# A change to a kernel

A Trainium2 kernel in raw Bass. Each change is traced through the code before it is run; then its result is given, and at the end why.

## The inputs

From the reference program:

~~~python
kernel_name = 'mk_seq_postln_d1_jaxref_r8_4b2c8f'
~~~

The reference program's inputs, by name, type and shape:

~~~text
L0_attn_hidden: float32 [4, 1024, 128]
L0_attn_norm1_w: float32 [128]
L0_attn_norm2_w: float32 [128]
L0_attn_g_wq: float32 [128, 128]
L0_attn_g_kv_down: float32 [128, 32]
L0_attn_g_k_up: float32 [32, 32]
L0_attn_g_v_up: float32 [32, 32]
L0_attn_g_wo: float32 [128, 128]
L0_attn_l_wq: float32 [128, 128]
L0_attn_l_wk: float32 [128, 32]
L0_attn_l_wv: float32 [128, 32]
L0_attn_l_wo: float32 [128, 128]
L0_ffn_sg_w: float32 [256, 128]
L0_ffn_su_w: float32 [256, 128]
L0_ffn_sd_w: float32 [128, 256]
L0_ffn_router_w: float32 [8, 128]
L0_ffn_routing_bias: float32 [8]
L0_ffn_wg: float32 [8, 256, 128]
L0_ffn_wu: float32 [8, 256, 128]
L0_ffn_wd: float32 [8, 128, 256]
~~~

## The kernel

This version passes the check below. Parts that the changes do not touch are left out, as marked.

~~~python
import math
from contextlib import ExitStack
import concourse.bass as bass
from concourse import mybir
F32 = mybir.dt.float32
U32 = mybir.dt.uint32
F16 = mybir.dt.float16
ALU = mybir.AluOpType
ACT = mybir.ActivationFunctionType
AX = mybir.AxisListType
P = 128
D = 128
# ... lines 13 to 19 left out
TILES = B * TPB
WINDOW = 32
CT = 4
CN = CT * P
CHUNKS = TILES // CT
# ... lines 25 to 28 left out
EXPERTS = 8
FF = 256
# ... lines 31 to 37 left out
BANK = 512
def nth(steps, name):
    return steps.index(name) + 1
LAYERS = 2
SLOT_COLS = 2 * BANK
RING_SLOTS = 2
PROB_SLOTS = 6
# ... lines 45 to 62 left out
SHARES = 3
FINAL = SHARES - 1
SHARE_CHUNKS = (4, 2, 2)
SHARE_TILES = tuple(CT * n for n in SHARE_CHUNKS)
TILES_SO_FAR = tuple(sum(SHARE_TILES[:n + 1]) for n in range(SHARES))
SHARE_FIRST = (0,) + TILES_SO_FAR[:-1]
POSITIONS = 2 * TILES + EXPERTS
# ... lines 70 to 137 left out
FILLED = {0: (1, 0), 1: (1, 1), 3: (2, 0)}
FILL_PAIRS = [c * CT // 2 + pair for c in FILLED for pair in range(CT // 2)]
# ... lines 140 to 144 left out
class Steps:
    def __init__(self, engine, steps, semaphore, value):
        self.engine, self.steps, self.semaphore, self.value = engine, steps, semaphore, value
    def __call__(self, name, instruction, *operands):
        before = self.value(nth(self.steps, name) - 1)
        if not isinstance(before, int) or before:
            self.engine.wait_ge(self.semaphore, before)
        instruction(*operands).then_inc(self.semaphore, 1)
def picked(part, name):
    return nth(P_DVE[part], name)
# ... lines 155 to 167 left out
def choose(dve, st, v, part, p_dve, ranked, stage):
    step = Steps(dve, P_DVE[part], p_dve, lambda n: n)
# ... lines 170 to 174 left out
    prob, is_, place, pick1, others, pick2, picks, slot = (
        v[n][:, 0:tiles, :] for n in ("prob", "is_", "place", "pick1", "others", "pick2", "picks", "slot"))
    top1, first, top2, total, slot1, slot2 = (
# ... lines 178 to 180 left out
    index, marked, table, base = st["index"], st["marked"], st["table"], v["base"]
# ... lines 182 to 214 left out
        step("earlier", dve.tensor_copy, slot, ranked[0])
    if stage == "scan":
        for n, shift in enumerate(SHIFTS[part]):
# ... lines 218 to 249 left out
        for n, shift in enumerate(END_SHIFTS[part]):
# ... lines 251 to 263 left out
        step("place", dve.scalar_tensor_tensor, block, block, start[:, 0:1], st["numbers"][:, 0:positions], ALU.add, ALU.add)
# ... lines 265 to 286 left out
    order, step, local = [], FIRST_STEP, iter((1, b, qt) for b in range(B) for qt in range(TPB))
# ... lines 288 to 312 left out
def attention_layers(nc, st):
    x, ident, ident_half, band = (st[k] for k in ("x", "ident", "ident_half", "band"))
# ... lines 315 to 322 left out
    for n, (tile, kt, pair, step) in enumerate(order):
# ... lines 324 to 330 left out
    for when, _, _, tile, _ in weighed_in:
# ... lines 332 to 365 left out
    before = {}
    for q in sorted(range(QTILES), key=first_weighed.get):
        before[q] = next((p for p in sorted(range(QTILES), key=first_weighed.get, reverse=True)
                          if bank_of[p] == bank_of[q] and first_weighed[p] < first_weighed[q]), None)
# ... lines 370 to 378 left out
        return PREPARE_SMALL if chunk in SMALL else PREPARE_FIRST if chunk == (0, 0, CT) else PREPARE_LOCAL if chunk[0] else PREPARE
# ... lines 380 to 384 left out
        for chunk, start in zip(CHUNK_ORDER, starts):
# ... lines 386 to 417 left out
    for chunk, start in zip(CHUNK_ORDER, starts):
# ... lines 419 to 428 left out
    for first, entries in ((starts[-1], FILL), (slot_step[N - LAST_LOCALS], FILL_END)):
# ... lines 430 to 435 left out
    with ExitStack() as ctx:
        def sb(name, shape, dt=F32):
            return ctx.enter_context(nc.sbuf_tensor(name, shape, dt))
        def ps(name, shape, dt=F32):
            return ctx.enter_context(nc.psum_tensor(name, shape, dt))
        def sem(name):
            return ctx.enter_context(nc.semaphore(name))
        def two(name, shape, dt=F32):
# ... lines 444 to 454 left out
        def scores_at(n, at_col, width):
            first = n % RING_SLOTS * SLOT_COLS + at_col
            return ps_s[:, first:first + width]
        def probs_at(n, at_col, width):
            first = n % PROB_SLOTS * SLOT_COLS + at_col
# ... lines 460 to 484 left out
        fill_gates, fill_silus, fill_ups, fill_hiddens, fill_downs, fill_moves, fill_adds = (
            sem(n) for n in ("fill_gates", "fill_silus", "fill_ups", "fill_hiddens", "fill_downs", "fill_moves", "fill_adds"))
        by_head = pairs[:].rearrange("p t s g i d -> p (t s g) i d")
        scored, exped, shut, banded, weighed = (sem(n) for n in ("scored", "exped", "shut", "banded", "weighed"))
        sums_turned, inverses, heads_ready, heads_turned, y_ready, added = (
            sem(n) for n in ("sums_turned", "inverses", "heads_ready", "heads_turned", "y_ready", "added"))
        squared, summed, logged, inverted = (sem(n) for n in ("squared", "summed", "logged", "inverted"))
        xn_ready, xt_turned, xt_ready, projected, rope, roped_ready = (
            sem(n) for n in ("xn_ready", "xt_turned", "xt_ready", "projected", "rope", "roped_ready"))
        head_squared, head_logged, head_inverted, norm, split, paired, turned, parts_out = (
            sem(n) for n in ("head_squared", "head_logged", "head_inverted", "norm", "split", "paired",
                             "turned", "parts_out"))
        values_out, keys_out = (sem(n) for n in ("values_out", "keys_out"))
        rows_cleared = sem("rows_cleared")
        r_loaded, r_dve, r_powered, r_turned, r_moved, r_logits, route_made = (
            sem(n) for n in ("r_loaded", "r_dve", "r_powered", "r_turned", "r_moved", "r_logits",
                             "route_made"))
        p_dve, p_exped, p_ranked = (st[n] for n in ("p_dve", "p_exped", "p_ranked"))
# ... lines 503 to 505 left out
        values_zeroed, blocks_zeroed, values_cleared, band_made, cleared = (
            sem(n) for n in ("values_zeroed", "blocks_zeroed", "values_cleared", "band_made", "cleared"))
# ... lines 508 to 531 left out
        def fill_tokens(n):
            first = FILL_PAIRS[n] * 2 % CT
# ... lines 534 to 569 left out
        def _(sp):
# ... lines 571 to 573 left out
            for name in ("weights", "w_router", "bias", "constants", "ids"):
                source = st["expert_ins"][name]
                sp.dma_start(st[name][:], source if len(source.shape) > 1 else source.partition_broadcast(P)
# ... lines 577 to 608 left out
        def _(pool):
            newest, sent = [], [0] * FINAL
# ... lines 611 to 624 left out
            def scale(chunk, k):
# ... lines 626 to 628 left out
                pool.tensor_tensor(xn[:, 0:n, :], x[:, tiles_of(chunk), :], rstd[:, 0:n].unsqueeze(2).to_broadcast([P, n, D]),
# ... lines 630 to 652 left out
            def spread_keys(chunk, k):
# ... lines 654 to 658 left out
                for part in range(FINAL):
# ... lines 660 to 681 left out
            def repeat_band():
# ... lines 683 to 689 left out
                repeat(band, BANK, half_band[:], 2 * REP, 2 * KEYS)
# ... lines 691 to 704 left out
            def make_route():
                pool.memset(half[:], -0.5).then_inc(route_made, 1)
                pool.memset(st["ones"][:], 1.0).then_inc(route_made, 1)
                pool.memset(st["earlier"][:], 1.0).then_inc(route_made, 1)
# ... lines 709 to 716 left out
                pool.affine_select(out=st["earlier"][:], in_=st["earlier"][:], compare_op=ALU.is_gt, fill=0.0, base=0,
                                   pattern=[[1, P]], channel_multiplier=-1).then_inc(route_made, 1)
                pool.wait_ge(route_made, ROUTE_MADE)
            def route_power(chunk, k):
                pool.wait_ge(r_dve, route_value(k, "var_eps"))
                pool.tensor_tensor(r_rstd[:], r_rstd[:], half[:, 0:CT], ALU.pow).then_inc(r_powered, 1)
                issued(r_powered, k + 1)
            def send(chunk, k, i):
                part = chosen_after[k]
                if i == 0:
                    pool.wait_ge(rows_cleared, 16 * ROWS_CLEARED)
                    pool.wait_ge(route_made, ROUTE_MADE)
                    pool.wait_ge(p_dve[part], picked(part, "index2"))
                    pool.wait_ge(r_dve, route_value(k, TOKEN))
                t, n = SHARE_FIRST[part] + i // 2, i % 2
                pool.indirect_dma_start(
                    st["x_rows"], bass.IndirectOffsetOnAxis(ap=st["index"][:, t, n:n + 1], axis=0), st["marked"][:, t, :], None
# ... lines 734 to 744 left out
            def fill_added(n):
                pool.wait_ge(fill_moves, n + 1)
                if not n:
                    pool.wait_ge(st["dispatched"][0], 16 * 2 * SHARE_TILES[0])
# ... lines 749 to 769 left out
        def _(act):
# ... lines 771 to 783 left out
            def zero(to, semaphore):
                act.activation(to.rearrange("p (n d) -> p n d", d=P), ident[:].unsqueeze(1).to_broadcast([P, to.shape[1] // P, P]),
# ... lines 786 to 801 left out
            def route_move(chunk, k):
                act.wait_ge(r_turned, k + 1)
                if k in FILLED:
                    act.wait_ge(weighed, batch_weighed(0, FILLED[k][0]))
# ... lines 806 to 812 left out
            def fill_gated(n):
# ... lines 814 to 818 left out
                act.activation(fill_gated_to[n % FILL_BUFFERS], of[:, 0:BANK], ACT.Silu).then_inc(fill_silus, 1)
                act.activation(fill_up_to[n % FILL_BUFFERS], of[:, BANK:], ACT.Copy).then_inc(fill_ups, 1)
# ... lines 821 to 829 left out
        def _(dve):
# ... lines 831 to 839 left out
            def sum_squares(chunk, k):
# ... lines 841 to 844 left out
                dve.tensor_scalar(mean[:, of], mean[:, of], 1.0 / D, RMS_EPS, ALU.mult, ALU.add).then_inc(summed, 1)
# ... lines 846 to 914 left out
            def move_parts(chunk, k, j):
# ... lines 916 to 925 left out
                first, width = (c + 2 * j) * P, min(2, size_of(chunk) - 2 * j) * P
                dve.tensor_copy(qs[b % QUERY_BATCHES][:, :, first:first + width], side_parts(chunk, j)[:, :, 0:width]).then_inc(parts_out, 1)
# ... lines 928 to 966 left out
            def route_step(k):
                return Steps(dve, R_STEPS, r_dve, lambda n, k=k: k * len(R_STEPS) + n)
# ... lines 969 to 974 left out
            def route_stats(chunk, k):
                for t in range(CT):
                    route_step(k)(f"stats{t}", dve.bn_stats, r_stats[:, t, :], x[:, tiles_of(chunk).start + t, :])
            def route_moments(chunk, k):
                for t in range(CT):
                    route_step(k)(f"moments{t}", dve.bn_aggr, r_moments[:, t, :], r_stats[:, t, :])
                route_step(k)("var_eps", dve.tensor_scalar, r_rstd[:], r_moments[:, :, 1], LN_EPS, None, ALU.add)
# ... lines 982 to 987 left out
            def route_bias(chunk, k):
# ... lines 989 to 992 left out
                first = k * CT - SHARE_FIRST[part]
                route_step(k)("logit", dve.tensor_tensor, choice["logits"][part][:, first:first + CT, :], side_logits(chunk),
                              st["bias"][:].unsqueeze(1).to_broadcast([P, CT, EXPERTS]), ALU.add)
            def choose_stage(chunk, k, stage):
# ... lines 997 to 1003 left out
                choose(dve, st, choice, part, p_dve[part], ranked, stage)
# ... lines 1005 to 1010 left out
        def _(pe):
            side_free = [None] * SIDES
            open_tiles = []
            def warm(*place):
                products, bank = WARM.get(place, (0, None))
# ... lines 1016 to 1025 left out
            def turn_tokens(chunk, k):
# ... lines 1027 to 1029 left out
                for t in range(size_of(chunk)):
                    last = pe.transpose(side_tokens(chunk)[:, t * P:(t + 1) * P], xn[:, t, :], ident[:])
# ... lines 1032 to 1059 left out
            def route_turn(chunk, k):
# ... lines 1061 to 1063 left out
                for t in range(CT):
                    last = pe.transpose(side_route(chunk)[:, t * P:(t + 1) * P], x[:, tiles_of(chunk).start + t, :], ident[:])
# ... lines 1066 to 1075 left out
            def choose_rank(chunk, k):
# ... lines 1077 to 1079 left out
                picks = choice["picks"][:, 0:SHARE_TILES[part], :]
                pe.wait_ge(p_dve[part], picked(part, "picks"))
                take_side(bank_for[chunk, "choose_rank"], p_dve[part], picked(part, "earlier"))
                pe.matmul(side_ranks(chunk)[:, 0], st["earlier"][:], picks, start=True, stop=True)
                pe.matmul(side_ranks(chunk)[:, 1], st["ones"][:], picks, start=True, stop=True).then_inc(p_ranked[part], 1)
            def score(n):
# ... lines 1086 to 1096 left out
                if layer:
                    blocks = key_blocks(qt)
                    for m, (kb, at_query, width, at_col) in enumerate(blocks):
                        first = qt * P + at_query
                        last = pe.matmul(scores_at(n, at_col, REP * width).rearrange("p (r q) -> p r q", r=REP),
                                         kd[b % 2][:, kb, :], qs[b % QUERY_BATCHES][:, :, first:first + width], start=True,
# ... lines 1103 to 1105 left out
                for j in range(2):
                    g = 2 * pair + j
                    rows = slice(g * KEYS, (g + 1) * KEYS)
                    last = pe.matmul(scores_at(n, j * BANK, BANK).rearrange("p (r q) -> p r q", r=REP),
# ... lines 1110 to 1112 left out
            def weigh(w):
# ... lines 1114 to 1147 left out
                for g in range(GROUPS):
                    last = pe.matmul(bank[g * VW:(g + 1) * VW, :, :], va[b % VALUE_BATCHES][:, kt, g, :],
                                     probs_at(n + g // 2, g % 2 * BANK, BANK).rearrange("p (r q) -> p r q", q=P),
# ... lines 1151 to 1166 left out
            def fill_down(n):
# ... lines 1168 to 1173 left out
                for t in range(2):
                    for f in range(2):
                        at_col = 2 * FF + f * D
                        last = pe.matmul(fill_sums(n)[:, t, :], hidden[:, f, t, :], weights[:, at_col:at_col + D], start=f == 0,
# ... lines 1178 to 1191 left out
PAIRS = POSITIONS // 2
# ... lines 1193 to 1196 left out
SHARED_FIRST = [8, 9, 10, 11]
SHARED_LAST = [j for j in range(TILES // 2) if j not in SHARED_FIRST + FILL_PAIRS]
SEQUENCE = ([("shared", j) for j in SHARED_FIRST] + [("routed", m) for m in range(PAIRS)] + [("shared", j) for j in SHARED_LAST])
ROUTED_AT = {m: n for n, (kind, m) in enumerate(SEQUENCE) if kind == "routed"}
SHARED_AT = {j: n for n, (kind, j) in enumerate(SEQUENCE) if kind == "shared"}
MARKED_AT = {ROUTED_AT[m] + 2: m // GROUP for m in range(0, PAIRS, GROUP)}
LATE_BEGIN = 0
LATE_MOMENTS = 2
LATE_SHIFT = 4
LATE_TOKENS = {5: (0, 2), 6: (2, 5), 7: (5, 8)}
LATE_TURNS = (8, 9)
LOGITS_AT = 10
LATE_EXP_AT = 10
FINAL_SENDS = 9
# ... lines 1211 to 1221 stand in the diff
STEPS = range(0, len(SEQUENCE) + 7)
def expert_phase(nc, ins, out, st):
    x, ident, weights, choice = (st[k] for k in ("x", "ident", "weights", "choice"))
    index, table, x_rows, dispatched = (st[k] for k in ("index", "table", "x_rows", "dispatched"))
    late = slice(LATE * CT, CHUNKS * CT)
# ... lines 1227 to 1232 stand in the diff
    with ExitStack() as ctx:
        def sb(name, shape, dt=F32):
            return ctx.enter_context(nc.sbuf_tensor(name, shape, dt))
        def ps(name, shape, dt=F32):
            return ctx.enter_context(nc.psum_tensor(name, shape, dt))
        def sem(name):
            return ctx.enter_context(nc.semaphore(name))
        x_in = sb("x_in", [P, LATE_TILES, D])
        choice["past"] = sb("past", [P, SHARE_POSITIONS[FINAL] * LISTS[FINAL]])
        tokens_t = sb("tokens_t", [P, TILES, P])
        acc = sb("acc", [P, TILES, D])
# ... lines 1244 to 1248 left out
        y = [sb(f"y{m}", [P, 2, D]) for m in range(PAIRS)]
        to_row, of_weight = sb("to_row", [P, PAIRS, 2], U32), sb("of_weight", [P, PAIRS, 2])
        is_first = sb("is_first", [P, GROUP, 2])
        chosen_y = [sb(f"chosen_y{f}", [P, CT, 2, D]) for f in range(CHUNKS)]
        result = [sb(f"result{p}", [P, CT, D]) for p in range(RESULTS)]
        stats = [sb(f"stats{f}", [P, CT, 6]) for f in range(CHUNKS)]
        moments = [sb(f"moments{f}", [P, CT, 2]) for f in range(CHUNKS)]
        rstd, shift = ([sb(f"{n}{f}", [P, CT]) for f in range(CHUNKS)] for n in ("rstd", "shift"))
        l_stats, l_moments = sb("l_stats", [P, LATE_TILES, 6]), sb("l_moments", [P, LATE_TILES, 2])
        l_rstd, l_shift = (sb(n, [P, LATE_TILES]) for n in ("l_rstd", "l_shift"))
        y_rows = nc.dram_tensor("y_rows", [2 * TILES * P + 2 * EXPERTS * P, D], F32).ap()
        ps_gu = [ps(f"ps_gu{p}", [P, 2, 2 * FF]) for p in range(2)]
# ... lines 1261 to 1267 stand in the diff
        rows_loaded = [sem(f"rows_loaded{p}") for p in range(RING)]
        marks_read = sem("marks_read")
        y_sent = [sem(f"y_sent{half}") for half in range(2)]
        rows_turned, rows_moved, tokens_turned, tokens_moved = (
            sem(n) for n in ("rows_turned", "rows_moved", "tokens_turned", "tokens_moved"))
        gates, silus, hiddens, h_turned, h_moved, downs, y_out = (
# ... lines 1274 to 1279 stand in the diff
        def after(engine, semaphore, value):
            if value > 0:
                engine.wait_ge(semaphore, value)
        def part_of(m):
            return sum(m >= end for end in SHARE_PAIRS)
        def half_of(m):
            return int(m >= EARLY_PAIRS)
        def chunk(c):
            return slice(c * CT, (c + 1) * CT)
        def routed(n):
            return SEQUENCE[n][0] == "routed"
        def routed_before(n):
            return sum(kind == "routed" for kind, _ in SEQUENCE[:max(n, 0)])
        def gate(n):
            return ps_gu[n % 2][:, :, 0:FF] if routed(n) else ps_gu[n % 2][:, 0].rearrange("p (t f) -> p t f", f=FF)
        def up(n):
            return ps_gu[n % 2][:, :, FF:] if routed(n) else ps_gu[n % 2][:, 1].rearrange("p (t f) -> p t f", f=FF)
        def beside(n):
            return n > ROUTED_AT[PAIRS - 1] and n % 2 == 1
        def y_of(n):
# ... lines 1300 to 1305 stand in the diff
        block = ctx.enter_context(nc.Block())
        @block.sync
        def _(sp):
            sp.dma_start(x_in[:], st["hidden_tiles"][:, late, :]).then_inc(x_loaded, 16)
            def load_chosen(half):
                sp.wait_ge(y_sent[half], 16 * 2 * (PAIRS - EARLY_PAIRS if half else EARLY_PAIRS))
                for f in [f for f in GATHERED_AT if (f >= SHARE_CHUNKS[0]) == bool(half)]:
                    of = y_rows[2 * f * CN:2 * (f + 1) * CN, :].rearrange("(t p k) d -> p t k d", p=P, k=2)
                    sp.dma_start(chosen_y[f][:], of).then_inc(chosen[f], 16)
            row_at = [sp.alloc_register(f"row{k}") for k in range(2 * GROUP)]
            for m in range(PAIRS):
                if m % GROUP == 0:
                    after(sp, p_dve[part_of(m)], picked(part_of(m), "row"))
                    sp.load(row_at, st["row_table"][0:1, 2 * m:2 * (m + GROUP)])
                    first_rows = [sp.snap(r, min_val=0, max_val=(X_BLOCKS - 1) * P) for r in row_at]
                if m == 0 or m in SHARE_PAIRS:
                    sp.wait_ge(dispatched[part_of(m)], 16 * 2 * SHARE_TILES[part_of(m)])
# ... lines 1323 to 1330 left out
            for p in range(RESULTS):
                sp.wait_ge(out_stored[p], 16 * CHUNKS // RESULTS)
        @block.gpsimd
        def _(pool):
            def late_power():
                pool.wait_ge(l_dve, nth(LATE_STEPS, "var_eps"))
                pool.tensor_tensor(l_rstd[:], l_rstd[:], st["half"][:], ALU.pow).then_inc(l_powered, 1)
            def dispatch():
                pool.wait_ge(p_dve[FINAL], picked(FINAL, "index2"))
                pool.wait_ge(l_tokens, LATE_TILES)
                for t in range(SHARE_FIRST[FINAL], TILES):
                    for k in range(2):
                        pool.indirect_dma_start(
                            x_rows, bass.IndirectOffsetOnAxis(ap=index[:, t, k:k + 1], axis=0), st["marked"][:, t, :], None
                        ).then_inc(dispatched[FINAL], 16)
            def send_y(m):
                pool.wait_ge(y_out, ROUTED_AT[m] + 1)
                for t in range(2):
                    pool.indirect_dma_start(
# ... lines 1350 to 1356 stand in the diff
                    t, k = SHARE_FIRST[1] + i // 2, i % 2
                    pool.indirect_dma_start(
                        x_rows, bass.IndirectOffsetOnAxis(ap=index[:, t, k:k + 1], axis=0), st["marked"][:, t, :], None
                    ).then_inc(dispatched[1], 16)
            dispatch_rest()
            late_power()
            for m in range(PAIRS):
# ... lines 1364 to 1368 left out
            for f in results:
                if f not in FILLED:
                    power(f)
        @block.scalar
        def _(act):
            def silu(n):
                act.wait_ge(gates, n + 1)
                after(act, hiddens, n - 1)
                act.activation(gated[n % 2][:], gate(n), ACT.Silu).then_inc(silus, 1)
            def move_rows(m):
                act.wait_ge(rows_turned, m + 1)
                after(act, gates, ROUTED_AT[m] - 1)
                act.activation(rows_t[m % 2][:], ps_x[:, 0:2, :], ACT.Copy).then_inc(rows_moved, 1)
            def move_tokens(c):
                act.wait_ge(tokens_turned, TURNED.index(c) + 1)
                act.activation(tokens_t[:, chunk(c), :], ps_x[:], ACT.Copy).then_inc(tokens_moved, 1)
            def move_hidden(n):
                act.wait_ge(h_turned, SEQUENCE[n][1] + 1)
                after(act, downs, n - 1)
                act.activation(hidden_t[n % 2][:], ps_h[:], ACT.Copy).then_inc(h_moved, 1)
            def store_result(f):
                place = results.index(f)
                act.wait_ge(f_result, CT * (place + 1))
                act.dma_start(out.rearrange("b (t p) d -> p (b t) d", p=P)[:, chunk(f), :], result[place % RESULTS][:]
# ... lines 1393 to 1402 stand in the diff
                for t in range(begin, end):
                    of = x[:, LATE * CT + t, :]
                    act.activation(of, of, ACT.Identity, bias=l_shift[:, t:t + 1], scale=l_rstd[:, t:t + 1]).then_inc(l_tokens, 1)
            for c in turned_at(-1):
                move_tokens(c)
            for step in STEPS:
                if step < len(SEQUENCE):
                    silu(step)
                    if step + 1 < len(SEQUENCE) and routed(step + 1):
                        move_rows(SEQUENCE[step + 1][1])
                if 0 <= step - 1 < len(SEQUENCE) and routed(step - 1):
# ... lines 1414 to 1418 left out
                if step == LATE_EXP_AT:
                    act.wait_ge(l_dve, nth(LATE_STEPS, "logit"))
                    act.activation(choice["logits"][FINAL][:], choice["logits"][FINAL][:], ACT.Exp, scale=-1.0).then_inc(p_exped[FINAL], 1)
                for f in [f for f, when in END_AT.items() if when + END_STEPS[f] == step]:
                    normed(f)
                    store_result(f)
        @block.vector
        def _(dve):
# ... lines 1427 to 1437 stand in the diff
                dve.wait_ge(silus, n + 1)
                if routed(n):
                    after(dve, h_turned, routed_before(n - 1))
                    to = hidden[n % 2][:]
                else:
                    after(dve, downs, n - 1)
                    to = hidden_t[n % 2][:].rearrange("p f t n -> p f (t n)")
                dve.tensor_tensor(to, up(n), gated[n % 2][:], ALU.mult).then_inc(hiddens, 1)
            def move_y(n):
                dve.wait_ge(downs, n + 1)
                kind, m = SEQUENCE[n]
                if kind == "routed":
                    dve.wait_ge(marks_read, len(MARKS) * (m // GROUP + 1))
                    dve.tensor_tensor(y[m][:], y_of(n), of_weight[:, m, :].unsqueeze(2).to_broadcast([P, 2, D]), ALU.mult
                                      ).then_inc(y_out, 1)
                    return
                c = m * 2 // CT
                if c in IN_TIME:
                    dve.wait_ge(f_dve[c], nth(END, "second"))
                base = acc if c in IN_TIME else x
                pair = slice(2 * m, 2 * m + 2)
                dve.tensor_tensor(acc[:, pair, :], base[:, pair, :], y_of(n), ALU.add).then_inc(y_out, 1)
                if c in IN_TIME:
                    dve.wait_ge(y_out, n + 1)
                    end_pair(c, m % 2)
            def read_marks(g):
                pairs = slice(g * GROUP, (g + 1) * GROUP)
                step = Steps(dve, MARKS, marks_read, lambda n: g * len(MARKS) + n)
                for m in range(g * GROUP, (g + 1) * GROUP):
                    dve.wait_ge(rows_loaded[m % RING], 32 * (m // RING + 1))
                if g * GROUP in SHARE_PAIRS:
                    part = part_of(g * GROUP)
                    dve.wait_ge(p_dve[part], picked(part, "weights_at"))
                of = rows[:, g * GROUP % RING:g * GROUP % RING + GROUP, :, :]
                step("is_first", dve.tensor_tensor, is_first[:], of[:, :, :, FIRST_EXPERT],
                     choice["expert"][:, 2 * g * GROUP:2 * (g + 1) * GROUP].rearrange("p (m t) -> p m t", t=2), ALU.is_equal)
                step("to_row", dve.scalar_tensor_tensor, to_row[:, pairs, :], is_first[:], -1.0, of[:, :, :, TO_ROW], ALU.mult,
                     ALU.add)
                step("gain", dve.tensor_tensor, is_first[:], is_first[:], of[:, :, :, GAIN_AT], ALU.mult)
                step("weight", dve.tensor_tensor, of_weight[:, pairs, :], is_first[:], of[:, :, :, WEIGHT], ALU.add)
# ... lines 1478 to 1485 stand in the diff
            for n in STEPS:
                if n < len(SEQUENCE):
                    multiply(n)
                if n in MARKED_AT:
                    read_marks(MARKED_AT[n])
                if 0 <= n - LAST < len(SEQUENCE):
                    move_y(n - LAST)
                if n == LATE_BEGIN:
                    dve.wait_ge(x_loaded, 16)
                    late_step()("sum", dve.tensor_tensor, x[:, late, :], x[:, late, :], x_in[:], ALU.add)
                    for t in range(LATE_TILES):
                        late_step()(f"stats{t}", dve.bn_stats, l_stats[:, t, :], x[:, LATE * CT + t, :])
                if n == LATE_MOMENTS:
                    for t in range(LATE_TILES):
                        late_step()(f"moments{t}", dve.bn_aggr, l_moments[:, t, :], l_stats[:, t, :])
                    late_step()("var_eps", dve.tensor_scalar, l_rstd[:], l_moments[:, :, 1], LN_EPS, None, ALU.add)
                if n == LATE_SHIFT:
                    dve.wait_ge(l_powered, 1)
                    late_step()("shift", dve.scalar_tensor_tensor, l_shift[:], l_moments[:, :, 0], -1.0, l_rstd[:], ALU.mult, ALU.mult)
                if n == LOGITS_AT:
                    dve.wait_ge(l_logits, 1)
                    late_step()("logit", dve.tensor_tensor, choice["logits"][FINAL][:], ps_r[:, 0],
                                st["bias"][:].unsqueeze(1).to_broadcast([P, LATE_TILES, EXPERTS]), ALU.add)
                for part, stage in [(part, stage) for part, at in PICK_AT.items() for stage, when in at.items() if when == n]:
                    if stage == "prob":
                        dve.wait_ge(p_exped[part], 1)
# ... lines 1512 to 1520 stand in the diff
                    end_step(f)("var_eps", dve.tensor_scalar, rstd[f][:], moments[f][:, :, 1], LN_EPS, None, ALU.add)
                for f in [f for f, when in END_AT.items() if when + END_STEPS[f] - 1 == n]:
                    dve.wait_ge(f_rstd, powers.index(f) + 1)
                    end_step(f)("shift", dve.scalar_tensor_tensor, shift[f][:], moments[f][:, :, 0], -1.0, rstd[f][:], ALU.mult,
                                ALU.mult)
        @block.tensor
        def _(pe):
# ... lines 1528 to 1532 left out
            def load_weights(m):
                if m in SHARE_PAIRS:
                    pe.wait_ge(p_dve[part_of(m)], picked(part_of(m), "table"))
# ... lines 1536 to 1539 left out
            def gate_up(n):
                kind, m = SEQUENCE[n]
                if kind == "routed":
                    pe.wait_ge(rows_moved, m + 1)
                else:
                    pe.wait_ge(tokens_moved, TURNED.index(2 * m // CT) + 1)
                after(pe, hiddens, n - 1)
                if kind == "routed":
                    for t, e in enumerate(weights_at[m]):
                        last = pe.matmul(ps_gu[n % 2][:, t, :], rows_t[m % 2][:, t, :], weights[:, bass.ds(e, 2 * FF)],
                                         start=True, stop=True)
                else:
                    for f in range(2 * FF // P):
                        last = pe.matmul(ps_gu[n % 2][:, f // 2, f % 2 * 2 * P:(f % 2 + 1) * 2 * P],
                                         weights[:, f * P:(f + 1) * P], tokens_t[:, 2 * m:2 * m + 2, :], start=True, stop=True)
                last.then_inc(gates, 1)
            def turn_hidden(n):
                pe.wait_ge(hiddens, n + 1)
                after(pe, h_moved, SEQUENCE[n][1])
                for t in range(2):
                    for f in range(2):
                        last = pe.transpose(ps_h[:, f, t, :], hidden[n % 2][:, t, f * P:(f + 1) * P], ident[:])
                last.then_inc(h_turned, 1)
            def turn_rows(m):
                pe.wait_ge(rows_loaded[m % RING], 32 * (m // RING + 1))
                side_free()
                side_moved["rows"] = (rows_moved, m + 1)
                for t in range(2):
                    last = pe.transpose(ps_x[:, t, :], rows[:, m % RING, t, 0:D], ident[:])
                last.then_inc(rows_turned, 1)
            def turn_tokens(c):
                side_free()
                side_moved["tokens"] = (tokens_moved, TURNED.index(c) + 1)
                for t in range(CT):
                    last = pe.transpose(ps_x[:, t, :], x[:, c * CT + t, :], ident[:])
                last.then_inc(tokens_turned, 1)
            def down(n):
                kind, m = SEQUENCE[n]
                if kind == "routed":
                    pe.wait_ge(h_moved, m + 1)
                else:
                    pe.wait_ge(hiddens, n + 1)
                after(pe, y_out, y_before(n) + 1)
                if beside(n):
                    pe.wait_ge(h_moved, PAIRS)
                y_to = y_of(n)
                for t in range(2):
                    for f in range(2):
                        at_col = 2 * FF + f * D
                        of = weights[:, bass.ds(weights_at[m][t] + at_col, D)] if kind == "routed" else \
# ... lines 1590 to 1595 stand in the diff
                if n < len(SEQUENCE):
                    gate_up(n)
                    if n + 1 < len(SEQUENCE) and routed(n + 1):
                        turn_rows(SEQUENCE[n + 1][1])
                if 0 <= n - 1 < len(SEQUENCE) and routed(n - 1):
                    turn_hidden(n - 1)
                if 0 <= n - LAST < len(SEQUENCE):
                    down(n - LAST)
                for part in [part for part, at in PICK_AT.items() if at.get("weights", -2) + 1 == n]:
                    pe.wait_ge(p_dve[part], picked(part, "picks"))
                    picks = choice["picks"][:, 0:SHARE_TILES[part], :]
                    pe.matmul(ps_r[:, 1], st["earlier"][:], picks, start=True, stop=True)
                    pe.matmul(ps_r[:, 2], st["ones"][:], picks, start=True, stop=True).then_inc(p_ranked[part], 1)
                if n == LOGITS_AT:
                    pe.wait_ge(tokens_moved, TURNED.index(CHUNKS - 1) + 1)
                    for t in range(LATE_TILES):
                        last = pe.matmul(ps_r[:, 0, t, :], tokens_t[:, LATE * CT + t, :], st["w_router"][:], start=True,
                                         stop=True)
                    last.then_inc(l_logits, 1)
                for c in turned_at(n):
                    if c >= LATE:
                        pe.wait_ge(l_tokens, CT * (c - LATE + 1))
# ... lines 1618 to 1623 stand in the diff
        up = ctx.enter_context(nc.sbuf_tensor("up", [32, 2 * KV], F32))
        ps_w = ctx.enter_context(nc.psum_tensor("ps_w", [P, 2 * KV], F32))
        latent_loaded, made, folded = (ctx.enter_context(nc.semaphore(n)) for n in ("latent_loaded", "made", "folded"))
        block = ctx.enter_context(nc.Block())
        first = [
            (st["norm_w"][0][:], ins["norm1_w"].rearrange("(p a) -> p a", a=1)),
            (st["wall"][0][:, 0:D], ins["g_wq"]),
# ... lines 1631 to 1634 left out
        second = [
# ... lines 1636 to 1642 left out
        def _(sp):
# ... lines 1644 to 1647 left out
            for to, of in second:
                sp.dma_start(to, of).then_inc(st["local_loaded"], 16)
        @block.scalar
        def _(act):
            for to, of in first:
                act.dma_start(to, of).then_inc(st["global_loaded"], 16)
        @block.gpsimd
        def _(pool):
            for m in ("ident", "ident_half", "zeros"):
# ... lines 1657 to 1660 left out
            for m, value in (("ident", 1.0), ("ident_half", 1.0)):
# ... lines 1662 to 1669 left out
        def _(dve):
            dve.wait_ge(folded, 1)
            dve.tensor_copy(st["wall"][0][:, D:PROJ], ps_w[:]).then_inc(folded, 1)
            dve.wait_ge(folded, 2)
def program(nc, ins, out):
    with ExitStack() as ctx:
        def sb(name, shape, dt=F32):
            return ctx.enter_context(nc.sbuf_tensor(name, shape, dt))
        st = {
            "marked": sb("marked", [P, TILES, ROW]),
            "ident": sb("ident", [P, P]), "ident_half": sb("ident_half", [P, P], F16),
# ... lines 1681 to 1684 left out
            "wo": [sb(f"wo{n}", [P, D]) for n in range(2)],
# ... lines 1686 to 1689 left out
        st.update(
            weights=sb("weights", [P, (1 + EXPERTS) * WEIGHTS]),
            constants=sb("constants", [P, CONSTANTS]),
            **{n: [ctx.enter_context(nc.semaphore(f"{n}{part}")) for part in range(SHARES)] for n in ("p_dve", "p_exped", "p_ranked")},
            expert_ins=ins, global_loaded=ctx.enter_context(nc.semaphore("global_loaded")),
            x_second=ctx.enter_context(nc.semaphore("x_second")), local_loaded=ctx.enter_context(nc.semaphore("local_loaded")), x_loaded=[ctx.enter_context(nc.semaphore(f"x_in_batch{b}")) for b in range(B)],
            choice=choice_tiles(sb), half=sb("half", [P, SHARE_TILES[FINAL]]),
            x=st["marked"][:, :, 0:D], ids=sb("ids", [P, TILES]), index=sb("index", [P, TILES, 2], U32),
            table=sb("table", [P, POSITIONS], U32), row_table=sb("row_table", [P, POSITIONS], U32), earlier=sb("earlier", [P, P]), ones=sb("ones", [P, P]),
            dispatched=[ctx.enter_context(nc.semaphore(f"dispatched{part}")) for part in range(SHARES)],
            x_rows=nc.dram_tensor("x_rows", [X_BLOCKS * P, ROW], F32).ap(),
            w_router=sb("w_router", [P, EXPERTS]), bias=sb("bias", [P, EXPERTS]),
# ... lines 1702 to 1705 left out
        for name, size in names.items():
# ... lines 1707 to 1726 left out
def kernel(**inputs):
# ... lines 1728 to 1730 left out
    a = {k.replace("L0_attn_", "").replace("L0_ffn_", ""): np.asarray(v) for k, v in inputs.items()}
    cos_g, sin_g = rotary(1000000.0)
    cos_l, sin_l = rotary(10000.0)
    def by_turn(wq):
        return wq.reshape(D, GROUPS, REP, HD).transpose(0, 2, 1, 3).reshape(D, HEADS * HD)
    def slices(shared, routed):
        return np.concatenate([shared[None], routed]).transpose(2, 0, 1)
    down = np.concatenate([a["sd_w"][None], a["wd"]]).reshape(1 + EXPERTS, D, FF // P, P).transpose(3, 0, 2, 1)
# ... lines 1739 to 1745 left out
    arrays = {
# ... lines 1747 to 1751 left out
        "weights": np.concatenate([slices(a["sg_w"], a["wg"]), slices(a["su_w"], a["wu"]),
                                   down.reshape(P, 1 + EXPERTS, -1)], axis=2).reshape(D, -1),
        "constants": constants,
        "w_router": a["router_w"].T, "bias": a["routing_bias"],
        "ids": rows[1:B * S * 2:2].reshape(TILES, P).T, "blank": blank,
    }
    arrays = {f"in_{k}": np.ascontiguousarray(v) for k, v in arrays.items()}
    nc = bacc.Bacc("TRN2", target_bir_lowering=False, num_devices=1)
    ins = {k[3:]: nc.dram_tensor(k, v.shape, mybir.dt.from_np(v.dtype), kind="ExternalInput").ap()
           for k, v in arrays.items()}
    out = nc.dram_tensor("out", (B, S, D), F32, kind="ExternalOutput").ap()
    program(nc, ins, out)
    return run_bass_kernel_spmd(nc, [arrays], core_ids=[0]).results[0]["out"]
~~~

## The check

Each version is built for the chip and then run in the instruction-level simulator with its race detector on. The run must end, and the outputs must be finite and agree with the reference within bounds. A version can fail by a data race, a semaphore race, a deadlock, NaN or inf, wrong values, a read of memory that it has not written, or a refusal by the build. The simulator fills memory that was never written with NaN and refuses most reads of bytes that still belong to an earlier tile. The race detector takes semaphore waits and drains, with what follows from them, as order. Queue order serves between TensorE's matmuls and transposes, except in the row-tile case below; on another engine it does not order a compute instruction's write after an earlier compute instruction's read, whatever the distance. It also counts as data races, when nothing orders them, two engines on one PSUM bank and 32-partition quadrant, reads included; two matmuls from different row tiles of one tiling mode into one bank and quadrant; and two Pool instructions in which different Q7 cores both read or both write the same 16 partitions, the cores being counted from each operand's start partition. A wait on an engine's compute instruction covers its earlier compute instructions. Most reads of SBUF or PSUM bytes last written under another tensor's name are refused, padding included.

## Change 1, to the kernel above

~~~diff
--- before.py
+++ after.py
@@ -1211,11 +1211,12 @@
 PICK_AT = {1: {'blocks': 5, 'ends': 7, 'starts': 7, 'past': 7, 'rows': 8, 'experts': 8}, 2: {'prob': 10, 'first': 10, 'second': 11, 'third': 11, 'weights': 11, 'totals': 12, 'scan': 12, 'slots': 12, 'slot1': 13, 'slot2': 13, 'blocks': 14, 'ends': 14, 'starts': 16, 'past': 19, 'rows': 20, 'experts': 20}}
 TURN_AT = {c: SHARED_AT[c * CT // 2] - 3 if c * CT // 2 in SHARED_LAST else SHARED_FIRST.index(c * CT // 2) // 2 - 1
            for c in range(LATE) if c not in FILLED} | {c: LATE_TURNS[c - LATE] for c in range(LATE, CHUNKS)}
-GATHERED_AT = {0: 34, 1: 36, 3: 38, 2: 40, 6: 45, 4: 46, 7: 47, 5: 49}
+GATHERED_AT = {0: 34, 1: 36, 3: 38, 2: 40, 6: 45, 4: 46, 7: 47, 5: 48}
 LAST = 2
 IN_TIME = [f for f, when in GATHERED_AT.items() if f not in FILLED and when <= SHARED_AT[2 * f] + LAST]
 END_AT = {f: SHARED_AT[2 * f + 1] + LAST if f in IN_TIME else when + 1 for f, when in GATHERED_AT.items()}
 END_STEPS = {f: 6 if f in FILLED else 2 for f in END_AT}
+BY_PRODUCT = [f for f in GATHERED_AT if f not in FILLED and f not in IN_TIME]
 POWER_BEFORE = {END_AT[f] - SHARED_AT[SHARED_FIRST[-1]] - LAST: f for f in FILLED}
 FINALS_AFTER = PAIRS - 1
 RESULTS = 4
@@ -1227,6 +1228,7 @@
     MARKS = ["is_first", "to_row", "gain", "weight"]
     END = (["first", "second"] + [f"{name}{t}" for pair in range(CT // 2) for name in ("stats", "moments")
                                   for t in range(2 * pair, 2 * pair + 2)] + ["var_eps", "shift"])
+    END_OF = [[name for name in END if f not in BY_PRODUCT or name not in ("first", "second")] for f in range(CHUNKS)]
     LATE_TILES = (CHUNKS - LATE) * CT
     LATE_STEPS = (["sum"] + [f"stats{t}" for t in range(LATE_TILES)] + [f"moments{t}" for t in range(LATE_TILES)]
                   + ["var_eps", "shift", "logit"])
@@ -1261,7 +1263,8 @@
         ps_h = ps("ps_h", [P, 2, 2, P])
         ps_y = ps("ps_y", [P, 2, D])
         ps_x = ps("ps_x", [P, CT, P])
-        ps_r = ps("ps_r", [P, 3, SHARE_TILES[FINAL], EXPERTS])
+        ps_r_bank = ps("ps_r", [P, BANK])
+        ps_r = ps_r_bank[:, 0:3 * SHARE_TILES[FINAL] * EXPERTS].rearrange("p (k t e) -> p k t e", k=3, e=EXPERTS)
         x_loaded, l_dve, l_powered, l_tokens, l_logits = (
             sem(n) for n in ("x_loaded", "l_dve", "l_powered", "l_tokens", "l_logits"))
         p_dve, p_exped, p_ranked = (st[n] for n in ("p_dve", "p_exped", "p_ranked"))
@@ -1274,6 +1277,7 @@
             sem(n) for n in ("gates", "silus", "hiddens", "h_turned", "h_moved", "downs", "y_out"))
         chosen = [sem(f"chosen{f}") for f in range(CHUNKS)]
         f_dve = [sem(f"f_dve{f}") for f in range(CHUNKS)]
+        f_summed = [sem(f"f_summed{f}") for f in range(CHUNKS)]
         f_rstd, f_result, out_stored = sem("f_rstd"), sem("f_result"), [sem(f"out_stored{p}") for p in range(RESULTS)]
         results = sorted(END_AT, key=END_AT.get)
         powers = results
@@ -1300,6 +1304,11 @@
             return ps_h[:].rearrange("p f t n -> p (f t n)")[:, 0:2 * D].rearrange("p (t d) -> p t d", d=D) if beside(n) else ps_y[:]
         def y_before(n):
             return max([k for k in range(n) if beside(k) == beside(n)], default=-1)
+        def summed_in(f):
+            of = [ps_x[:], ps_r_bank[:], ps_gu[0][:, 0, :], ps_gu[0][:, 1, :]][BY_PRODUCT.index(f)]
+            return of if len(of.shape) == 3 else of[:, 0:CN].rearrange("p (t d) -> p t d", d=D)
+        def final(f, t):
+            return summed_in(f)[:, t, :] if f in BY_PRODUCT else acc[:, f * CT + t, :]
         def turned_at(step):
             return [c for c, when in TURN_AT.items() if when == step]
         TURNED = sorted(TURN_AT, key=TURN_AT.get)
@@ -1350,7 +1359,7 @@
                         y_rows, bass.IndirectOffsetOnAxis(ap=to_row[:, m, t:t + 1], axis=0), y[m][:, t, :], None
                     ).then_inc(y_sent[half_of(m)], 16)
             def power(f):
-                pool.wait_ge(f_dve[f], nth(END, "var_eps"))
+                pool.wait_ge(f_dve[f], nth(END_OF[f], "var_eps"))
                 pool.tensor_tensor(rstd[f][:], rstd[f][:], st["half"][:, 0:CT], ALU.pow).then_inc(f_rstd, 1)
             def dispatch_rest():
                 for i in range(SENT_INSIDE, 2 * SHARE_TILES[1]):
@@ -1393,10 +1402,10 @@
                               ).then_inc(out_stored[place % RESULTS], 16)
             def normed(f):
                 place = results.index(f)
-                act.wait_ge(f_dve[f], nth(END, "shift"))
+                act.wait_ge(f_dve[f], nth(END_OF[f], "shift"))
                 after(act, out_stored[place % RESULTS], 16 * (place // RESULTS))
                 for t in range(CT):
-                    act.activation(result[place % RESULTS][:, t, :], acc[:, f * CT + t, :], ACT.Identity, bias=shift[f][:, t:t + 1],
+                    act.activation(result[place % RESULTS][:, t, :], final(f, t), ACT.Identity, bias=shift[f][:, t:t + 1],
                                    scale=rstd[f][:, t:t + 1]).then_inc(f_result, 1)
             def late_tokens(begin, end):
                 act.wait_ge(l_dve, nth(LATE_STEPS, "shift"))
@@ -1427,11 +1436,11 @@
             def late_step():
                 return Steps(dve, LATE_STEPS, l_dve, lambda n: n)
             def end_step(f):
-                return Steps(dve, END, f_dve[f], lambda n: n)
+                return Steps(dve, END_OF[f], f_dve[f], lambda n: n)
             def end_pair(f, pair):
                 step = end_step(f)
                 for t in range(2 * pair, 2 * pair + 2):
-                    step(f"stats{t}", dve.bn_stats, stats[f][:, t, :], acc[:, f * CT + t, :])
+                    step(f"stats{t}", dve.bn_stats, stats[f][:, t, :], final(f, t))
                 for t in range(2 * pair, 2 * pair + 2):
                     step(f"moments{t}", dve.bn_aggr, moments[f][:, t, :], stats[f][:, t, :])
             def multiply(n):
@@ -1478,8 +1487,6 @@
             def combine(f, n):
                 step = end_step(f)
                 dve.wait_ge(chosen[f], 16)
-                if f not in IN_TIME and f not in FILLED:
-                    dve.wait_ge(y_out, SHARED_AT[2 * f + 1] + 1)
                 step("first", dve.tensor_tensor, acc[:, chunk(f), :], (x if f in IN_TIME or f in FILLED else acc)[:, chunk(f), :],
                      chosen_y[f][:, :, 0, :], ALU.add)
                 step("second", dve.tensor_tensor, acc[:, chunk(f), :], acc[:, chunk(f), :], chosen_y[f][:, :, 1, :], ALU.add)
@@ -1512,9 +1519,11 @@
                     if stage == "totals":
                         dve.wait_ge(p_ranked[part], 1)
                     choose(dve, st, choice, part, p_dve[part], [ps_r[:, 1 + k] for k in range(2)], stage)
-                for f in [f for f, when in GATHERED_AT.items() if when == n]:
+                for f in [f for f, when in GATHERED_AT.items() if when == n and f not in BY_PRODUCT]:
                     combine(f, n)
                 for f in [f for f, when in END_AT.items() if when == n]:
+                    if f in BY_PRODUCT:
+                        dve.wait_ge(f_summed[f], 1)
                     if f not in IN_TIME:
                         for pair in range(CT // 2):
                             end_pair(f, pair)
@@ -1590,6 +1599,16 @@
                             weights[:, at_col:at_col + D]
                         last = pe.matmul(y_to[:, t, :], hidden_t[n % 2][:, f, t, :], of, start=f == 0, stop=f == 1)
                 last.then_inc(downs, 1)
+            def open_sum(f):
+                pe.wait_ge(y_out, SHARED_AT[2 * f + 1] + 1)
+                pe.wait_ge(rows_moved, PAIRS)
+                pe.wait_ge(p_dve[FINAL], picked(FINAL, "earlier"))
+                pe.wait_ge(hiddens, len(SEQUENCE))
+                pe.matmul(summed_in(f), ident[:], acc[:, chunk(f), :], start=True, stop=False)
+            def close_sum(f):
+                pe.wait_ge(chosen[f], 16)
+                pe.matmul(summed_in(f), ident[:], chosen_y[f][:, :, 0, :], start=False, stop=False)
+                pe.matmul(summed_in(f), ident[:], chosen_y[f][:, :, 1, :], start=False, stop=True).then_inc(f_summed[f], 1)
             for c in turned_at(-1):
                 turn_tokens(c)
             for n in STEPS:
@@ -1618,6 +1637,10 @@
                     turn_tokens(c)
                 if n + 2 < len(SEQUENCE) and routed(n + 2) and SEQUENCE[n + 2][1] % GROUP == 0:
                     load_weights(SEQUENCE[n + 2][1])
+            for f in BY_PRODUCT:
+                open_sum(f)
+            for f in BY_PRODUCT:
+                close_sum(f)
 def setup_phase(nc, ins, st):
     with ExitStack() as ctx:
         down_t = ctx.enter_context(nc.sbuf_tensor("down_t", [32, D], F32))
~~~

### Trace

1. The diff, hunk by hunk.
   - `GATHERED_AT[5]` goes from 49 to 48, and a list `BY_PRODUCT` is added.
   - `END_OF[f]` drops "first" and "second" for those chunks.
   - `ps_r` becomes a view of a whole-bank tensor `ps_r_bank`.
   - A semaphore `f_summed[f]` is added per chunk.
   - `summed_in` places sums in `ps_x`, `ps_r_bank` and the two banks of `ps_gu[0]`; `final` selects the PSUM sum or `acc`.
   - `power`, `normed`, `end_step` and `end_pair` use `END_OF` and `final`.
   - `combine` loses its `y_out` wait and skips `BY_PRODUCT`.
   - The vector loop gains `dve.wait_ge(f_summed[f], 1)` at `END_AT`.
   - The tensor queue gains `open_sum` and `close_sum`, run after its step loop.

2. Sizes. `SHARE_CHUNKS = (4, 2, 2)` with CT = 4 gives SHARE_TILES (16, 8, 8), so TILES = 32 and CHUNKS = 8. POSITIONS = 2*32 + 8 = 72 and PAIRS = 36. `FILL_PAIRS` is 0, 1, 2, 3, 6, 7. `SHARED_LAST` is therefore 4, 5, 12, 13, 14, 15. SEQUENCE has 4 + 36 + 6 = 46 entries. Routed m sits at 4 + m, the last at 39. SHARED_AT is 8→0, 9→1, 10→2, 11→3, 4→40, 5→41, 12→42, 13→43, 14→44, 15→45. STEPS is 0 to 52.

3. The derived lists. IN_TIME needs `when <= SHARED_AT[2 * f] + LAST`. Chunk 2 has 40 <= 42, yes; 6 has 45 <= 44, no; 4 has 46 <= 2, no; 7 has 47 <= 46, no; 5 has 48 <= 4, no. So IN_TIME = [2] and BY_PRODUCT = [6, 4, 7, 5]: four chunks for four places, so no index runs out. 6 goes to `ps_x`, 4 to `ps_r_bank`, 7 and 5 to the halves of `ps_gu[0]`. END_AT is 0:35, 1:37, 3:39, 2:43, 6:46, 4:47, 7:48, 5:49. With END_STEPS = 2 the last store is at step 51, inside STEPS. `results` is 0, 1, 3, 2, 6, 4, 7, 5, and stores fall at 41, 43, 45, 45, 48, 49, 50, 51 in that same order, so the `f_result` counts hold.

4. `END_OF` counts. For a product chunk the list is stats0, stats1, moments0, moments1, stats2, stats3, moments2, moments3, var_eps, shift: ten names. `Steps` waits for the count before each name in the same list, and `power` and `normed` use `END_OF[f]` too: 9 and 10. For other chunks nothing is removed, so `nth(END, "second")` in `move_y`, reached only for chunk 2, still means 2. Consistent.

5. PSUM operands. `ps_x` is [P, 4, 128] fp32, 2 KiB, and `ps_gu[0][:, 0, :]` is 512 fp32, 2 KiB. A matmul of 512 columns fits one bank if each tensor starts on a bank. Could `ps_x` start in mid-bank after the 1 KiB `ps_y`? The allocator's padding is not printed. Sharing would place `ps_y` (read by `move_y`) and `ps_x` (written by turns) in one bank. With padding the sum is 4 banks + 1 + 1 + 1 + 1 = 8, before and after alike, since `ps_r` held 192 columns of a bank already. The view has k=3, e=8, t=8, and all old indexings of `ps_r` stay valid. The operands of the new matmuls, `ident`, `acc` and `chosen_y`, are SBUF fp32, legal for TensorE; ident as stationary operand returns the moving one unchanged. `bn_stats` and the Identity activation take one PSUM tensor input, which the Trainium skill allows (PSUM page).

6. Accumulation. Each sum opens with `start=True` and adds twice with `start=False`. Four opens come before any close; could one `first_mm` clear another's bits? The clear covers one 2 KiB bank, and the four sums lie in four different tensors or banks. Closed by `summed_in`.

7. Earlier readers of the reused banks. `open_sum` waits for `rows_moved` 36; the last `ps_x` user is the turn of row 35, issued at n = 38, after chunk 2's tokens at 40 - 3 = 37. ACT's in-order move of rows 35 comes after that token move. `ps_gu` readers are covered by `hiddens` 46, since `multiply` waits `silus, n + 1` and itself reads `up`. The ranks in `ps_r` are read by the vector engine in steps 12 and about, long before `multiply(45)` at step 45. These close.

8. The `y_out` wait in `open_sum`: `pe.wait_ge(y_out, SHARED_AT[2 * f + 1] + 1)`. For 6 this is SHARED_AT[13] + 1 = 44; for 4 it is 2; for 7 it is SHARED_AT[15] + 1 = 46; for 5 it is 4. `y_out` rises by one per `move_y(n)`, in both branches. `move_y(n)` runs on the vector engine at step n + 2, from `move_y(n - LAST)`. So the value 46 needs `move_y(45)`, at vector step 47. Does anything in the vector queue before step 47 depend on the tensor queue's tail?

9. Vector step 46, in order: `multiply` is skipped (46 is not below 46), `move_y(44)` brings `y_out` to 45, then the END_AT loop matches f = 6 and issues `dve.wait_ge(f_summed[6], 1)`. The only increment of `f_summed[6]` is on the last matmul of `close_sum(6)`.

10. The tensor queue. Can its step loop finish first? `down(45)` at n = 47 waits `hiddens` 46 (vector step 45) and `y_out` for `y_before(45)`: 45 is beside, the previous beside entry is 43, so `y_out >= 44`, met at vector step 45. `down(44)` needs `y_before` 42, so 43, met. The loop ends. `open_sum(6)` needs 44: met. `open_sum(4)` needs 2: met. `open_sum(7)` needs 46. Both loops are whole passes, `for f in BY_PRODUCT: open_sum(f)` and only then `for f in BY_PRODUCT: close_sum(f)`, so `close_sum(6)` stands behind `open_sum(7)`.

11. The cycle: the tensor queue waits in `open_sum(7)` for `y_out` 46; the vector queue holds the missing increment at step 47 behind its step 46 wait for `f_summed[6]`; that increment stands behind `open_sum(7)`. `y_out` is made in this phase and printed increments come only from `move_y`. No timing avoids it, since both queues issue their waits in program order.

12. Remaining places. `chosen[f]` is issued from the sync queue after `y_sent`; `close_sum` waits 16. In the vector loop the removed wait in `combine` concerned only product chunks, which no longer go there; its role moves to `open_sum`. `normed` reads PSUM after the vector's shift and after `f_summed`, and the four banks differ, so ACT on one chunk and the vector engine on the next do not meet.

13. Weighing. The possible bank-start refusal of step 5 rests on unprinted allocation and is weak. No race is found before the stall. The circular wait of steps 8 to 11 is certain on every schedule: a hang, with the vector engine at step 46 and the tensor engine in `open_sum(7)`, is the forecast.

Verdict before the run: it deadlocks (chance of passing: 3 in 100).

### Result

The version deadlocked.

~~~text
DeadlockException: Deadlock detected!
simulate(): machine quiescent with 21 timeline(s) still parked — deadlock:
  core 0 I-11968: parked on SemWait { wait: SyncWait { sync_type: semaphore, id: 200, ant_name: Some("y_out"), wait_mode: sem_ge_imm, wait_value: Some(46), wait_reg: None }, receive_overhead_ns: 12 }
  core 0 I-8173: parked on SemWait { wait: SyncWait { sync_type: semaphore, id: 227, ant_name: Some("out_stored0"), wait_mode: sem_ge_imm, wait_value: Some(32), wait_reg: None }, receive_overhead_ns: 0 }
  core 0 I-8517: parked on SemWait { wait: SyncWait { sync_type: semaphore, id: 215, ant_name: Some("f_dve6"), wait_mode: sem_ge_imm, wait_value: Some(9), wait_reg: None }, receive_overhead_ns: 35 }
  core 0 I-8930: parked on SemWait { wait: SyncWait { sync_type: semaphore, id: 215, ant_name: Some("f_dve6"), wait_mode: sem_ge_imm, wait_value: Some(10), wait_reg: None }, receive_overhead_ns: 4 }
  core 0 I-9648: parked on SemWait { wait: SyncWait { sync_type: semaphore, id: 223, ant_name: Some("f_summed6"), wait_mode: sem_ge_imm, wait_value: Some(1), wait_reg: None }, receive_overhead_ns: 7 }
[cut]
~~~

## Trying a fix

Steps 8 to 11 found this fault. The parked `y_out` wait for 46 is `open_sum(7)`; the parked `f_summed6` wait for 1 is the vector queue at step 46. The `f_dve6` waits for 9 and 10 are `power(6)` and `normed(6)`, and `out_stored0` for 32 is the final output wait. The rest is cut.

~~~diff
--- before.py
+++ after.py
@@ -1638,8 +1638,9 @@
                 if n + 2 < len(SEQUENCE) and routed(n + 2) and SEQUENCE[n + 2][1] % GROUP == 0:
                     load_weights(SEQUENCE[n + 2][1])
-            for f in BY_PRODUCT:
-                open_sum(f)
-            for f in BY_PRODUCT:
-                close_sum(f)
+            for first in range(0, len(BY_PRODUCT), 2):
+                for f in BY_PRODUCT[first:first + 2]:
+                    open_sum(f)
+                for f in BY_PRODUCT[first:first + 2]:
+                    close_sum(f)
 def setup_phase(nc, ins, st):
     with ExitStack() as ctx:
~~~

The order becomes open 6, 4, close 6, 4, open 7, 5, close 7, 5. The first pair needs `y_out` 44, reached at vector step 45, so steps 46 and 47 get `f_summed6` and `f_summed4`. Step 47 issues `move_y(45)` before its own wait, which gives 46 to `open_sum(7)`. Each sum keeps its own bank and its bank waits. The remaining risk is a race or a wrong value in the PSUM sums, which the hang kept from running. Chance of passing: 88 in 100.

The patched version passed the check.

The run confirms that pairing the opens and closes ends the cycle and that all four PSUM sums pass the check; the patched version was not run on a chip. The patch cures the fault and keeps the matmul sums. It gives up part of the batch: `open_sum(5)`, whose `y_out` count of 4 is met early, now stands behind `close_sum(6)` and `close_sum(4)`, with their waits for `chosen`. No hunk was tested alone.

## Why change 1 failed

The deciding rule is queue order: a wait holds everything behind it in its queue, so the instruction that makes a count must not stand behind a wait that itself depends on that count.

Before the change, `combine` waited on `y_out` in the vector queue itself. For chunk 6 it did so at step 45, after `move_y(43)` of the same step, and the vector queue waited for no chunk's final sum from the tensor queue.

A chip would hang too; the Trainium skill's page on debugging hangs lists an unsatisfiable set of semaphore waits as a cause.

The trace in hindsight. Steps 8 to 11 decided it, and they hold.

Step 4's counts for `power` and `normed` hold as well.

Step 5's doubt about where `ps_x` starts rested on unprinted allocation; the patched version has the same tensors and passed. Step 7's claim that ACT moves rows 35 after chunk 2's tokens rests partly on left-out lines. The hang came before any of those sums was read; the run of the patched version shows no fault there.

To carry over. When a vector-engine sum moves to matmuls issued in one batch, find the highest vector-made count that the tensor queue waits for ahead of each sum's increment, and the step at which the vector queue waits for that sum: the instruction that makes the count must come before that wait in the vector queue. Counts that the tensor queue waits for only after the increment do not matter for that sum.
